# A change to a kernel

A Trainium2 kernel in Tile. Each change is traced through the code before it is run; then its result is given, and at the end why.

## The inputs

From the reference program:

~~~python
kernel_name = 'mk_conv_attn_hybrid_d2_conv_nchw256_b1f00c'
~~~

The reference program's inputs, by name, type and shape:

~~~text
x: float32 [4, 256, 64, 64]
L0_conv_w_in: float32 [256, 256]
L0_conv_w_out: float32 [256, 256]
L0_conv_w_gate: float32 [256, 256]
L0_conv_b_gate: float32 [256]
L0_conv_ln_g: float32 [256]
L0_conv_ln_b: float32 [256]
L0_conv_m_in_w: float32 [1024, 256]
L0_conv_m_conv_w: float32 [512, 4]
L0_conv_m_conv_b: float32 [512]
L0_conv_m_xproj_w: float32 [48, 512]
L0_conv_m_dt_w: float32 [512, 16]
L0_conv_m_dt_b: float32 [512]
L0_conv_m_Alog: float32 [512, 16]
L0_conv_m_D: float32 [512]
L0_conv_m_out_w: float32 [256, 512]
L1_attn_W_in: float32 [1160, 256]
L1_attn_conv_w: float32 [640, 4]
L1_attn_conv_b: float32 [640]
L1_attn_dt_bias: float32 [8]
L1_attn_A_log: float32 [8]
L1_attn_Dp: float32 [8]
L1_attn_gnorm_w: float32 [512]
L1_attn_norm_w: float32 [256]
L1_attn_W_out: float32 [256, 512]
L1_ffn_gate_w: float32 [256, 8]
L1_ffn_gate_b: float32 [8]
L1_ffn_w1: float32 [8, 256, 1024]
L1_ffn_b1: float32 [8, 1024]
L1_ffn_w2: float32 [8, 1024, 256]
L1_ffn_b2: float32 [8, 256]
~~~

## The kernel

This version passes the check below. Parts that the changes do not touch are left out, as marked.

~~~python
from bisect import insort
from contextlib import ExitStack
from heapq import heappop, heappush
import numpy as np
import concourse.bass as bass
import concourse.tile as tile
from concourse import mybir
from concourse.masks import make_identity
from concourse._compat import with_exitstack
F32 = mybir.dt.float32
U32 = mybir.dt.uint32
AF = mybir.ActivationFunctionType
ALU = mybir.AluOpType
AX = mybir.AxisListType
PSUM = bass.MemoryType.PSUM
DRAM = bass.MemoryType.DRAM
P = 128
T = 256
Q = 128
NS = T // Q
C = 256
DI = 512
KC = C // P
KD = DI // P
NST = 16
SQ = 4
R = P // SQ
NG = DI // R
DTR = 16
NH = 8
HD = 64
N2 = 64
TAPS = 4
DTK = 32
NE = 8
FF = 1024
KF = FF // P
FRONT0 = -25
# ... lines 39 to 45 stand in the diff
    @property
    def shape(self):
        return self.like.shape
    def _then(self, step, like, box=None):
        return Part(self.root, self.steps + (step,), like, box or self.box)
    def __getitem__(self, key):
# ... lines 52 to 64 left out
    def to_broadcast(self, shape):
        return self._then(lambda t: t.to_broadcast(shape), np.broadcast_to(self.like, shape))
    def partition_broadcast(self, n):
        return self._then(lambda t: t.partition_broadcast(n), np.broadcast_to(self.like[None], (n, *self.like.shape)))
    def rearrange(self, how, **sizes):
        return self._then(lambda t: t.rearrange(how, **sizes), self.like)
# ... lines 71 to 95 left out
        self.seq, self.engine, self.slot, self.step = seq, engine, slot, step
        self.calls, self.weight, self.lag = [], 0.0, 0.0
# ... lines 98 to 103 left out
class Plan:
# ... lines 105 to 112 left out
    def tile(self, make, shape, ring, depth, psum=False):
        return Part(Root(ring, depth, make, psum), (), np.broadcast_to(np.float32(0), shape), None)
    def fixed(self, ap):
# ... lines 116 to 118 left out
    def slot(self, n, step=0):
        self.now, self.step = n + step, step
    def note(self, engine, weight, f, args, kw, outs, ins, join=None, lag=0.0, port=False, ride=False):
        op = self.ops[-1] if join is not None and self.open == (join, self.now) else None
        if op is None:
            op = Op(len(self.ops), engine, self.now, self.step)
            self.ops.append(op)
        self.open = (join, self.now) if join is not None else None
        op.calls.append((f, args, kw))
        op.weight += weight
        op.lag = max(op.lag, lag)
        op.port, op.ride = op.port or port, op.ride or ride
        for parts, writes in ((ins, False), (outs, True)):
            for p in parts:
                if not isinstance(p, Part):
                    continue
                root = p.root
                if root not in op.roots:
                    op.roots.append(root)
                    root.left += 1
                    root.first = root.first or op
                for other, wrote, box in root.seen:
                    if other is not op and (writes or wrote) and p.meets(box):
                        op.deps.add(other)
                if writes and p.box is None:
                    root.seen.clear()
                root.seen.append((op, writes, p.box))
        return op
    @staticmethod
    def width(p):
        n = 1
        for d in p.shape[1:]:
            n *= d
        return n
    @staticmethod
    def on_sbuf(p):
# ... lines 155 to 164 stand in the diff
        self.note("ACT", w, self.nc.scalar.activation, (out, src, func), kw, (out,), (src, *kw.values()))
    def copy(self, out, src):
        self.note("ACT", 0.2 + self.width(out) / 1200, self.nc.scalar.copy, (out, src), {}, (out,), (src,))
    def acts(self, weight, calls):
        key = object()
        for f, args, out, src in calls:
            self.note("ACT", weight, f, args, {}, (out,) if out is not None else (), (src,), join=key)
    def dve(self, name, *args, **kw):
        out, *rest = (*args, *kw.values())
        tensors = [a for a in rest if isinstance(a, Part) or hasattr(a, "ap")]
        n = max(self.width(a) for a in (out, *tensors))
        port = len([a for a in tensors if self.on_sbuf(a) and self.width(a) > 1]) > 1
        if name == "tensor_tensor_scan":
            n, port = 2 * n, False
        op = self.note("DVE", 0.14 + n / 960, getattr(self.nc.vector, name), args, kw, (out,), rest, port=port)
        op.scan = name == "tensor_tensor_scan"
# ... lines 181 to 187 stand in the diff
        f = (self.nc.scalar if engine == "ACT" else self.nc.sync).dma_start
        self.note(engine, 0.47, f, (out, src), {}, (out, also), (src,), lag=lag)
    def scatter(self, out, rows, src, bound):
        def f(out, rows, src):
            return self.nc.gpsimd.indirect_dma_start(
                out=out,
                out_offset=bass.IndirectOffsetOnAxis(ap=rows, axis=0),
                in_=src,
                in_offset=None,
# ... lines 197 to 203 stand in the diff
            op.missing = len(op.deps)
            for d in op.deps:
                d.users.append(op)
            op.ready = 0.0
        waiting = {e: [] for e in engines}
        could = {e: [] for e in engines}
        free = dict.fromkeys(engines, 0.0)
        port = {"DVE": 0.0, "POOL": 0.0}
        rings, queues, events = {}, {}, [0.0]
        for op in sorted(self.ops, key=lambda o: (o.slot, o.seq), reverse=True):
# ... lines 214 to 216 left out
        for op in self.ops:
            if not op.missing:
                heappush(waiting[op.engine], (0.0, op.seq, op))
# ... lines 220 to 231 left out
        while done < len(self.ops):
# ... lines 233 to 238 left out
            for e in engines:
# ... lines 240 to 263 left out
                if e == "DVE":
                    scan = op if op.scan else None
                    before, last = last, op
# ... lines 267 to 275 left out
                for u in op.users:
# ... lines 277 to 281 left out
                    if not u.missing:
                        heappush(waiting[u.engine], (u.ready, u.seq, u))
# ... lines 284 to 298 left out
def tile_conv_attn_hybrid(ctx: ExitStack, tc: tile.TileContext, a: dict, out: bass.AP, cap: int, st: int):
    nc = tc.nc
    mm = nc.tensor.matmul
    act = nc.scalar.activation
    tt = nc.vector.tensor_tensor
    ts = nc.vector.tensor_scalar
    x = a["x"]
    NB, _, L = x.shape
    NCH = L // T
    NT = NB * L
    NSLOT = NE * cap
    names = iter(range(10**9))
    def nm(s):
        return f"{s}_{next(names)}"
    const = ctx.enter_context(tc.tile_pool(name="const", bufs=1))
    dram1 = ctx.enter_context(tc.tile_pool(name="dram1", bufs=1, space=DRAM))
    tok_d = dram1.tile([NT, C], F32, name="tok_d")
    buf_d = dram1.tile([NSLOT + st, ROW], F32, name="buf_d")
    ident = const.tile([P, P], F32, name="ident")
# ... lines 318 to 324 left out
    one_c = column(1.0)
    eps5_c = column(1e-5)
    EPS = 1.1920928955078125e-07
    epsb_c = column(EPS * 1e-5)
    def mixers(es):
        wp = es.enter_context(tc.tile_pool(name="weights", bufs=1))
        dram2 = es.enter_context(tc.tile_pool(name="dram2", bufs=3, space=DRAM))
        wk = es.enter_context(tc.tile_pool(name="work", bufs=1))
        pw = es.enter_context(tc.tile_pool(name="pw", bufs=1, space=PSUM))
        pu = es.enter_context(tc.tile_pool(name="pu", bufs=1, space=PSUM))
        py_p = es.enter_context(tc.tile_pool(name="py", bufs=1, space=PSUM))
        def load(name, eng=nc.sync):
            src = a[name]
            t = wp.tile(list(src.shape), F32, name=f"w_{name}", tag=f"w_{name}")
            eng.dma_start(t, src)
            return t
        def bank_a():
            return pw.tile([P, 512], F32, name=nm("bank_a"), tag="a", bufs=2)
        w_in = load("w_in")
        w_gate = load("w_gate")
        b_gate = load("b_gate")
        ln_g = load("ln_g")
        ln_b = load("ln_b")
        m_in = load("m_in_w")
        m_cw = load("m_conv_w")
        m_cb = load("m_conv_b")
        m_xp = load("m_xproj_w")
        m_dtw = load("m_dt_w")
        dt_one = load("dt_one")
        neg_a0 = load("m_Alog")
        m_d = load("m_D")
        m_out = load("m_out_w")
# ... lines 357 to 363 stand in the diff
        s_cbbc = load("conv_b_bc", nc.scalar)
        s_dtb = load("dt_bias", nc.scalar)
        neg_a1 = load("A_log", nc.scalar)
# ... lines 367 to 373 stand in the diff
        ts(neg_a1, neg_a1, -1.0, None, ALU.mult)
# ... lines 375 to 381 stand in the diff
            return t
        mean_c = filled(1.0 / C, [P, P], "mean_c")
        ones = filled(1.0, [P, P], "ones")
        def mask(name, base, cm, step):
            t = wp.tile([P, P], F32, name=name, tag=name)
            nc.gpsimd.affine_select(
                out=t, in_=ones, pattern=[[step, P]], compare_op=ALU.is_ge, fill=0.0, base=base, channel_multiplier=cm
# ... lines 389 to 395 stand in the diff
            t = wp.tile([rows, n, rows], F32, name=name, tag=name)
# ... lines 397 to 403 stand in the diff
        tt(sum4, ident[:, :R], ident[:, R : 2 * R], ALU.add)
        for i in range(2, SQ):
            tt(sum4, sum4, ident[:, i * R : (i + 1) * R], ALU.add)
        def taps(scales, name):
            t = wp.tile([P, NG, R], F32, name=name, tag=name)
            for g in range(NG):
                nc.gpsimd.tensor_scalar(t[:, g], sum4, scales[:, g : g + 1], None, ALU.mult)
# ... lines 411 to 413 left out
        pt_s = bank_a()
        w_nat = wk.tile([P, KC, C], F32, name="w_nat", tag="sq", bufs=1)
# ... lines 416 to 421 left out
        pt_s = bank_a()
# ... lines 423 to 431 left out
        nc.scalar.copy(w_gate, pt_s.rearrange("p (k g) -> p k g", k=KC))
        w_cen = wp.tile([P, KC, C], F32, name="w_cen", tag="w_cen")
        w_mean = wp.tile([P, KC], F32, name="w_mean", tag="w_mean")
        for k in range(KC):
            nc.vector.tensor_reduce(w_mean[:, k : k + 1], w_in[:, k], AX.X, ALU.add)
        ts(w_mean, w_mean, -1.0 / C, None, ALU.mult)
        for k in range(KC):
            ts(w_cen[:, k], w_in[:, k], w_mean[:, k : k + 1], None, ALU.add)
        w_res = w_in
# ... lines 441 to 446 stand in the diff
            for k in range(KC):
                mm(pt_s[:, o : o + 1], m_in[:, k, o * P : (o + 1) * P], ln_b[:, k : k + 1], start=k == 0, stop=k == KC - 1)
        nc.scalar.copy(m_inb, pt_s[:, : 2 * KD])
        for k in range(KC):
            ts(m_in[:, k], m_in[:, k], ln_g[:, k : k + 1], None, ALU.mult)
        g_cen = g_w
        pt_s = bank_a()
        for k in range(KC):
# ... lines 455 to 460 stand in the diff
        nc.gpsimd.iota(
            base_slot, pattern=[[cap, NE]], base=0, channel_multiplier=0, allow_small_or_imprecise_dtypes=True
        )
        n_slots = wp.tile([P, NS], F32, name="n_slots", tag="n_slots")
# ... lines 465 to 471 stand in the diff
        )
        SETS = "natural_log_exp_and_others"
        nc.scalar.preload_act_table_set(SETS)
        r = Plan(tc)
        def work(shape, tag, bufs=1):
            return r.tile(lambda: wk.tile(shape, F32, name=nm(tag), tag=tag, bufs=bufs), shape, tag, bufs)
        def bank(pool, tag, bufs):
            def get(*shape):
                make = lambda: pool.tile([P, *shape], F32, name=nm(tag), tag=tag, bufs=bufs)
                return r.tile(make, [P, *shape], tag, bufs, psum=True)
            return get
        bank_a, bank_b, bank_c = bank(pw, "a", 2), bank(pw, "b", 1), bank(pw, "c", 2)
        bank_u = bank(pu, "ub", 1)
        bank_y = bank(py_p, "py", 1)
        def scratch(shape, tag):
            return r.tile(lambda: dram2.tile(shape, F32, name=nm(tag), tag=tag), shape, tag, 3)
        dests = r.fixed(dest_all)
        routed = r.fixed(buf_d)
        def load_x(k_, tag):
# ... lines 491 to 498 stand in the diff
            r.act(dst, src, AF.Ln, bias=eps, scale=scale)
            r.act(dst, dst, AF.Exp, scale=-0.5)
        def over_channels(t):
            return t[:, None, :].to_broadcast([P, KC, T])
        def halo(raw, tag, first):
            if first:
                r.gps("memset", raw[:, :, : TAPS - 1], 0.0)
            else:
                r.gps("tensor_copy", raw[:, :, : TAPS - 1], carry[tag])
        def keep(raw, tag):
            tail = work([raw.shape[0], raw.shape[1], TAPS - 1], f"tail_{tag}", 2)
            r.gps("tensor_copy", tail, raw[:, :, T:])
# ... lines 511 to 517 left out
        def tapped(d, j):
            t = work([P, SQ, T], "raw4", 3)
            for k in range(TAPS):
                r.dma(
                    "SP",
                    t[k * R : (k + 1) * R],
                    d[j * SQ : (j + 1) * SQ, :, k : k + T].rearrange("g c l -> c g l"),
                )
            return t
        def convolve(raw4, weights, j, dst, bias, get):
            pi = get(T)
            for i in range(SQ):
                r.mm(pi[i * R : (i + 1) * R], weights[:, j * SQ + i], raw4[:, i], start=True, stop=True)
            r.act(dst, pi, AF.Identity, bias=bias[:, j : j + 1])
# ... lines 532 to 540 stand in the diff
            xin = load_x(k_, "xin")
            k_.at(FRONT0 + 1)
            pc = bank_a(KC, T)
            for m in range(KC):
                for k in range(KC):
                    r.mm(pc[:, m], w_cen[:, k, m * P : (m + 1) * P], xin[:, k], start=k == 0, stop=k == KC - 1)
            sq = work([P, KC, T], "sq", 1)
            r.act(sq, pc, AF.Square)
            k_.pre0 = pre0 = work([P, KC + 2 * KD, T], "pre0")
            pg = bank_a(KC, T)
# ... lines 551 to 556 left out
            pv = bank_a(T)
            for k in range(KC):
                r.mm(pv, mean_c, sq[:, k], start=k == 0, stop=k == KC - 1)
            rstd = work([P, T], "rstd", 2)
# ... lines 561 to 565 left out
            for half in range(2):
                k_.at(FRONT0 + 3 + half)
                for mp in range(2):
# ... lines 569 to 574 left out
                    for m in range(2):
                        j = mp * 2 + m
                        o = half * KD + j
                        dst = raw[:, j, TAPS - 1 :] if half == 0 else pre0[:, KC + j]
                        r.act(dst, pi[:, m], AF.Identity, bias=m_inb[:, o : o + 1])
# ... lines 580 to 582 left out
            for j in range(KD):
                k_.at(FRONT0 + 5 + j)
                part = tapped(d, j)
                k_.at(FRONT0 + 7 + j)
                convolve(part, taps_m, j, pre0[:, KC + KD + j], m_cb, bank_a)
        def mid0(k_):
            pre0 = k_.pre0
# ... lines 590 to 610 stand in the diff
            dt = work([P, KD, T], "mid", 3)
            for mp in range(2):
                pp = bank_a(2, T)
                for m in range(2):
                    j = mp * 2 + m
                    r.mm(pp[:, m], m_dtw[:, j * P : (j + 1) * P], dbl[: DTR + 1], start=True, stop=True)
                r.act(e[:, mp * 2 : mp * 2 + 2], pp, AF.Abs)
                r.act(dt[:, mp * 2 : mp * 2 + 2], pp, AF.Relu)
            k_.at(MID0 + 3)
            r.act(e, e, AF.Exp, scale=-1.0)
            r.act(w, e, AF.Identity, bias=one_c)
# ... lines 622 to 642 left out
        def scan(k_):
# ... lines 644 to 646 left out
            for f in range(SQ):
                k_.at(f - AHEAD)
                t = work([P, 2, T], "bc4", SQ + 1)
                for q in range(SQ):
                    for s in range(2):
                        r.dma("SP", t[q * R : (q + 1) * R, s], k_.bc_d[s, f * SQ + q, :].partition_broadcast(R))
                bc4.append(t)
            for j in range(KD):
                both = []
                for name, src in (("dt4", k_.dt_d), ("u4", k_.u_d)):
                    k_.at(j * SQ - AHEAD)
                    t = work([P, SQ, T], name, 2)
                    for q in range(SQ):
                        r.dma(
                            "SP", t[q * R : (q + 1) * R], src[j * SQ : (j + 1) * SQ].rearrange("g c l -> c g l")
# ... lines 662 to 672 stand in the diff
                    r.gps("tensor_tensor", e0, e0, k_.prev.hlast[:, sl], ALU.mult)
                for f in range(SQ):
                    u = j * SQ + f
                    bc = bc4[f]
                    k_.at(u - 1)
                    da = decay_tile()
                    for q in range(SQ):
                        r.act(da[:, q, 1:], dt4[:, q, 1:], AF.Exp, scale=neg_a0[:, j * SQ + q, f : f + 1])
                    k_.at(u)
                    ub = bank_u(SQ, T)
                    r.tt(ub, u4, bc[:, 0, None, :].to_broadcast([P, SQ, T]), ALU.mult)
                    if later:
                        r.tt(ub[:, :, 0], ub[:, :, 0], e0[:, :, f], ALU.add)
                    h = work([P, SQ, T], "h", 3)
                    r.dve("tensor_tensor_scan", h.flat(), da.flat(), ub.flat(), 0.0, ALU.mult, ALU.add)
                    k_.at(u + 1)
                    r.copy(k_.hlast[:, sl, f], h[:, :, T - 1])
                    p = work([P, SQ, T], "p", 2)
                    r.gps("tensor_tensor", p, h, bc[:, 1, None, :].to_broadcast([P, SQ, T]), ALU.mult, ride=True)
                    k_.at(u + 2)
# ... lines 693 to 712 stand in the diff
            z = work([P, KC, T], "z")
            r.dma("SP", z, k_.z_d.rearrange("k p l -> p k l"))
            k_.at(TAIL)
            po = bank_b(KC, T)
# ... lines 717 to 758 stand in the diff
            halo(rbc, "rbc", first)
            k_.at(TAIL + 4)
            for mp in range(2):
                pi = bank_b(2, T)
                for m in range(2):
                    o = DI + (mp * 2 + m) * P
                    for k in range(KC):
                        r.mm(pi[:, m], s_in[:, k, o : o + P], xn[:, k], start=k == 0, stop=k == KC - 1)
                r.copy(raw[:, mp * 2 : mp * 2 + 2, TAPS - 1 :], pi)
            keep(raw, "raw1")
            d = to_taps(raw, "raw1_d")
            k_.at(TAIL + 5)
            pi = bank_b(T)
            o = 2 * DI
            for k in range(KC):
                r.mm(pi, s_in[:, k, o : o + P], xn[:, k], start=k == 0, stop=k == KC - 1)
# ... lines 775 to 788 stand in the diff
                pi = bank_b(2, T)
                for m in range(2):
                    o = (mp * 2 + m) * P
                    for k in range(KC):
                        r.mm(pi[:, m], s_in[:, k, o : o + P], xn[:, k], start=k == 0, stop=k == KC - 1)
                r.copy(pre1[:, mp * 2 : mp * 2 + 2], pi)
            k_.at(TAIL + 6)
            e = work([P, NS, NH], "de", 2)
            w = work([P, NS, NH], "dw", 2)
            r.act(e, v, AF.Abs)
            r.act(e, e, AF.Exp, scale=-1.0)
            r.act(w, e, AF.Identity, bias=one_c)
# ... lines 801 to 820 left out
        def ssd(k_):
            sz = k_.pre1[:, :KD]
# ... lines 823 to 839 left out
            for s in range(NS):
# ... lines 841 to 876 left out
                po = bank_c(KD, Q)
# ... lines 878 to 887 left out
                r.tt(sz[:, :, sl], sz[:, :, sl], po, ALU.mult)
                ph = bank_c(hh, HD)
# ... lines 890 to 892 left out
                r.tt(new, state, hend[:, :, None].to_broadcast([P, hh, HD]), ALU.mult)
                r.tt(new, new, ph, ALU.add)
                carry["state"] = new
            k_.at(SSD + 7)
            k_.sq = work([P, KD, T], "cum")
            r.act(k_.sq, sz, AF.Square)
        def back1(k_):
# ... lines 900 to 941 stand in the diff
                return t[:, :, None].to_broadcast([P, NS, NE])
            def along(t):
                return t[:, None].to_broadcast([P, NS, NE])
            ex = small("ex")
            r.tt(ex, pl, rstd.to_broadcast([P, NS, NE]), ALU.mult)
            r.tt(ex, ex, along(g_b), ALU.add)
            red = work([P, 5, NS], "red", 2)
            top, den, best, pos, slot = (red[:, i] for i in range(5))
            r.dve("tensor_reduce", top, ex, AX.X, ALU.max)
            r.tt(ex, ex, per(top), ALU.subtract)
            hot = work([P, NS, NE], "hot", 2)
            r.dve("scalar_tensor_tensor", hot, ex, 0.0, along(rank), ALU.is_equal, ALU.mult)
            r.act(ex, ex, AF.Exp)
            k_.at(BACK + 3)
# ... lines 956 to 962 stand in the diff
                r.gps("memset", seen[:, 0], 0.0)
            else:
                r.gps("tensor_tensor", seen[:, 0], carry["seen"][:, NS - 1], carry["hot"][:, NS - 1], ALU.add)
            for s in range(1, NS):
# ... lines 967 to 985 stand in the diff
        n_clear = 16
        for i in range(n_clear):
            r.slot(2 * i)
            k = NSLOT // n_clear // P
            dst = buf_d[i * P * k : (i + 1) * P * k, :].rearrange("(p k) w -> p k w", p=P)
            r.dma("SP", dst, blank[:, None].to_broadcast([P, k, ROW]), lag=12.0, also=routed)
        dst = buf_d[NSLOT:].rearrange("(p k) w -> p k w", p=P)
        r.dma("SP", dst, blank[:, None].to_broadcast([P, st // P, ROW]), lag=12.0, also=routed)
        lag = 2
        for i in range(len(chunks) + lag):
            one = chunks[i] if i < len(chunks) else None
            two = chunks[i - lag] if i >= lag else None
            if one:
                front0(one)
            todo = []
            if one:
                one.at(MID0)
                todo.append(one.pre0)
            if two:
                two.at(SSD - 1)
# ... lines 1006 to 1012 stand in the diff
            if one:
                for stage in (mid0, scan, tail0, front1):
                    stage(one)
            if two:
                ssd(two)
                back1(two)
        seen = work([P, NS, NE], "seen", 2)
        r.gps("tensor_tensor", seen[:, 0], carry["seen"][:, NS - 1], carry["hot"][:, NS - 1], ALU.add)
        total = bank_c(NE)
        r.mm(total, ones, seen[:, 0], start=True, stop=True)
        r.copy(r.fixed(counts), total)
        r.issue()
    def experts(es):
        wp = es.enter_context(tc.tile_pool(name="expert_w", bufs=3))
        wk = es.enter_context(tc.tile_pool(name="expert_work", bufs=2))
        pt_p = es.enter_context(tc.tile_pool(name="pt", bufs=2, space=PSUM))
        ph_p = es.enter_context(tc.tile_pool(name="ph", bufs=4, space=PSUM))
        po_p = es.enter_context(tc.tile_pool(name="po", bufs=2, space=PSUM))
# ... lines 1031 to 1034 left out
        def line(shape, name, dt=F32):
            return cp.tile([P, *shape], dt, name=name, tag=name)
        def iota(shape, name, pattern, cm=0):
# ... lines 1038 to 1042 left out
        one = line([NE], "one")
# ... lines 1044 to 1079 left out
        W1, W2 = KC * FF, KF * C
        for i in range(nblk):
            w = wp.tile([P, W1 + W2 + KF + C], F32, name=nm("w"), tag="w")
            gather(w, a["w_exp"], w_at[:, i : i + 1], NE * P)
            w1 = w[:, :W1].rearrange("p (k f) -> p k f", k=KC)
            w2 = w[:, W1 : W1 + W2].rearrange("p (k d) -> p k d", k=KF)
            b1 = w[:, W1 + W2 : W1 + W2 + KF]
            b2 = w[:, W1 + W2 + KF :]
            rows = wk.tile([P, nj, ROW], F32, name=nm("rows"), tag="rows", bufs=4)
            for j in range(nj):
# ... lines 1090 to 1098 stand in the diff
                for j in range(nj):
                    nc.tensor.transpose(pt[:, k, j * P : (j + 1) * P], tn[:, j, k * P : (k + 1) * P], ident)
            nc.vector.tensor_copy(xt, pt)
            hid = wk.tile([P, KF, st], F32, name=nm("hid"), tag="hid")
            for f in range(KF):
                ph = ph_p.tile([P, st], F32, name=nm("ph"), tag="ph")
                for k in range(KC):
                    mm(ph, w1[:, k, f * P : (f + 1) * P], xt[:, k], start=k == 0, stop=k == KC - 1)
                if f % 4 != 3:
                    act(hid[:, f], ph, AF.Relu, bias=b1[:, f : f + 1])
                else:
                    ts(hid[:, f], ph, b1[:, f : f + 1], 0.0, ALU.add, ALU.max)
            y = wk.tile([P, nj, C], F32, name=nm("y"), tag="y")
            fixed = wk.tile([P, nj, C], F32, name=nm("fixed"), tag="fixed")
            ok = wk.tile([P, nj, C], U32, name=nm("ok"), tag="ok", bufs=1)
            po = po_p.tile([P, nj, C], F32, name=nm("po"), tag="po")
            for j in range(nj):
                for f in range(KF):
# ... lines 1117 to 1129 stand in the diff
                    out_offset=bass.IndirectOffsetOnAxis(ap=number[:, j : j + 1], axis=0),
                    in_=fixed[:, j],
                    in_offset=None,
                    bounds_check=NT - 1,
                    oob_is_err=False,
                )
    def turn(es):
        wk = es.enter_context(tc.tile_pool(name="out_work", bufs=6))
        pt_p = es.enter_context(tc.tile_pool(name="out_ps", bufs=6, space=PSUM))
        W = 512
        nj = W // P
        for b in range(NB):
            for c in range(L // W):
                i = b * L + c * W
                rows = wk.tile([P, nj, C], F32, name=nm("outrows"), tag="outrows")
                nc.sync.dma_start(rows, tok_d[i : i + W].rearrange("(j p) d -> p j d", p=P))
                o = wk.tile([P, KC, W], F32, name=nm("o"), tag="o")
                for k in range(KC):
                    pt = pt_p.tile([P, W], F32, name=nm("pto"), tag="pto")
# ... lines 1149 to 1174 left out
    at = {k[8:]: np.asarray(v) for k, v in i.items() if k.startswith("L1_attn_")}
# ... lines 1176 to 1218 left out
def kernel(**inputs):
# ... lines 1220 to 1224 left out
    cap = max(1, math.ceil(1.25 * nb * hh * ww / NE))
    nc = bacc.Bacc("TRN2", target_bir_lowering=False, num_devices=1)
    arrays, args = {}, {}
    for name, v in given.items():
        arrays[f"in_{name}_dram"] = v
        args[name] = nc.dram_tensor(
# ... lines 1231 to 1237 left out
~~~

## The check

Each version is built for the chip and then run in the instruction-level simulator with its race detector on. The run must end, and the outputs must be finite and agree with the reference within bounds. A version can fail by a data race, a semaphore race, a deadlock, NaN or inf, wrong values, a read of memory that it has not written, or a refusal by the build. The simulator fills memory that was never written with NaN and refuses most reads of bytes that still belong to an earlier tile. Tile gives a tile its slot at its first write; tiles of one tag take their slots in the order in which the code first writes them, while other ready work may be reordered; a deadlock over slots is found when the kernel is built.

## Change 1, to the kernel above

~~~diff
--- before.py
+++ after.py
@@ -39,7 +39,9 @@
 MID0 = -16
 TAIL, SSD, BACK = 18, 29, 37
 AHEAD = 4
-ROW = C + 4
+SHIFT = {}
+TOK = 4
+ROW = TOK + C
 class Part:
     def __init__(self, root, steps, like, box):
         self.root, self.steps, self.like, self.box = root, steps, like, box
@@ -155,10 +157,10 @@
         return not (isinstance(p, Part) and p.root.psum) and not isinstance(p, (int, float)) and p is not None
     def mm(self, out, left, right, **kw):
         rows, n = out.shape[0], self.width(right)
-        w = max(0.3, n / 600) if rows > 64 else max(0.2, n / 1000) if rows > 32 else max(0.2, n / 1100)
+        w = max(0.24, n / 550) if rows > 64 else max(0.16, n / 900) if rows > 32 else max(0.15, n / 1500)
         self.note("PE", w, self.nc.tensor.matmul, (out, left, right), kw, (out,), (left, right), join=out.root)
     def transpose(self, out, src, ident):
-        w = 0.06 + 0.1 * src.shape[0] / P
+        w = 0.08 + 0.1 * src.shape[0] / P
         self.note("PE", w, self.nc.tensor.transpose, (out, src, ident), {}, (out,), (src,), join=out.root)
     def act(self, out, src, func, **kw):
         w = 0.2 + self.width(out) / 1200
@@ -181,7 +183,7 @@
     def tt(self, out, a, b, op):
         self.dve("tensor_tensor", out, a, b, op)
     def gps(self, name, *args, ride=False):
-        w = 0.17 + self.width(args[0]) * 2.1e-3
+        w = 0.3 + self.width(args[0]) * 2.02e-3
         f = getattr(self.nc.gpsimd, name)
         self.note("POOL", w, f, args, {}, (args[0],), args[1:], port=True, ride=ride)
     def dma(self, engine, out, src, lag=4.5, also=None):
@@ -197,7 +199,7 @@
                 bounds_check=bound,
                 oob_is_err=False,
             )
-        self.note("POOL", 1.0, f, (out, rows, src), {}, (out,), (rows, src), lag=4.0)
+        self.note("POOL", 1.8, f, (out, rows, src), {}, (out,), (rows, src), lag=4.0)
     def order(self):
         engines = ("PE", "DVE", "ACT", "POOL", "SP")
         for op in self.ops:
@@ -357,7 +359,8 @@
         w_out = load("w_out")
         act(neg_a0, neg_a0, AF.Exp)
         ts(neg_a0, neg_a0, -1.0, None, ALU.mult)
-        s_in = load("W_in", nc.scalar)
+        s_in = wp.tile([P, KC, 2 * DI + 2 * N2 + NH + NE], F32, name="w_W_in", tag="w_W_in")
+        nc.scalar.dma_start(s_in[:, :, :-NE], a["W_in"])
         s_cw = load("conv_w", nc.scalar)
         s_cb = load("conv_b", nc.scalar)
         s_cwbc = load("conv_w_bc", nc.scalar)
@@ -367,7 +370,8 @@
         s_d = load("Dp", nc.scalar)
         s_gn = load("gnorm_w", nc.scalar)
         s_nw = load("norm_w", nc.scalar)
-        s_out = load("W_out", nc.scalar)
+        s_out = wp.tile([P, KD, C + NE], F32, name="w_W_out", tag="w_W_out")
+        nc.scalar.dma_start(s_out[:, :, :C], a["W_out"])
         g_w = load("gate_w", nc.scalar)
         g_b = load("gate_b", nc.scalar)
         act(neg_a1, neg_a1, AF.Exp)
@@ -375,7 +379,7 @@
         for k in range(KC):
             ts(s_in[:, k], s_in[:, k], s_nw[:, k : k + 1], None, ALU.mult)
         for k in range(KD):
-            ts(s_out[:, k], s_out[:, k], s_gn[:, k : k + 1], None, ALU.mult)
+            ts(s_out[:, k, :C], s_out[:, k, :C], s_gn[:, k : k + 1], None, ALU.mult)
         def filled(value, shape, name):
             t = wp.tile(shape, F32, name=name, tag=name)
             nc.gpsimd.memset(t, value)
@@ -389,7 +393,6 @@
             )
             return t
         upto = mask("upto", 0, -1, 1)
-        before = mask("before", -1, -1, 1)
         after = mask("after", -1, 1, -1)
         def diagonal(scales, name):
             rows, n = scales.shape
@@ -397,7 +400,6 @@
             for i in range(n):
                 nc.gpsimd.tensor_scalar(t[:, i], ident[:rows, :rows], scales[:, i : i + 1], None, ALU.mult)
             return t
-        diag_d0 = diagonal(m_d, "diag_d0")
         diag_d1 = diagonal(s_d, "diag_d1")
         diag_bc = diagonal(s_cwbc, "diag_bc")
         sum4 = wp.tile([P, R], F32, name="sum4", tag="sum4")
@@ -441,6 +443,7 @@
         for k in range(KC):
             blk = w_res[:, k, k * P : (k + 1) * P]
             tt(blk, blk, ident, ALU.add)
+        ts(w_out, w_out, 0.5, None, ALU.mult)
         m_inb = wp.tile([P, 2 * KD], F32, name="m_inb", tag="m_inb")
         pt_s = bank_a()
         for o in range(2 * KD):
@@ -455,6 +458,19 @@
             mm(pt_s[:, :NE], mean_c, g_w[:, k], start=k == 0, stop=k == KC - 1)
         for k in range(KC):
             tt(g_cen[:, k], g_w[:, k], pt_s[:, :NE], ALU.subtract)
+        nc.scalar.copy(s_in[:, :, -NE:], g_cen)
+        for k in range(KD):
+            pt_s = bank_a()
+            for m in range(KC):
+                nc.tensor.transpose(pt_s[:, m * P : (m + 1) * P], s_out[:, k, m * P : (m + 1) * P], ident)
+            turned = wk.tile([P, KC, P], F32, name=nm("turned"), tag="sq", bufs=1)
+            nc.scalar.copy(turned, pt_s[:, :C].rearrange("p (m l) -> p m l", m=KC))
+            pt_s = bank_a()
+            for m in range(KC):
+                mm(pt_s[:, :NE], turned[:, m], g_cen[:, m], start=m == 0, stop=m == KC - 1)
+            nc.scalar.copy(s_out[:, k, C:], pt_s[:, :NE])
+        py = py_p.tile([P, 512], F32, name="py0", tag="py", bufs=1)
+        mm(py, ident, s_in[:, 0, :512], start=True, stop=True)
         rank = wp.tile([P, NE], F32, name="rank", tag="rank")
         nc.gpsimd.iota(rank, pattern=[[-1, NE]], base=NE, channel_multiplier=0, allow_small_or_imprecise_dtypes=True)
         base_slot = wp.tile([P, NE], F32, name="base_slot", tag="base_slot")
@@ -465,7 +481,7 @@
         nc.gpsimd.memset(n_slots, float(NSLOT))
         blank = wp.tile([P, ROW], F32, name="blank", tag="blank")
         nc.gpsimd.memset(blank, 0.0)
-        nc.gpsimd.memset(blank[:, C + 3 :], float(NT))
+        nc.gpsimd.memset(blank[:, 3:TOK], float(NT))
         number = wp.tile([P, NS], F32, name="number", tag="number")
         nc.gpsimd.iota(
             number, pattern=[[P, NS]], base=0, channel_multiplier=1, allow_small_or_imprecise_dtypes=True
@@ -491,8 +507,11 @@
             xin = work([P, KC, T], tag)
             r.dma("SP", xin, x[k_.b].rearrange("(k p) l -> p k l", p=P)[:, :, k_.c * T : (k_.c + 1) * T])
             return xin
-        def silus(*tiles):
+        def half_tanh(t):
+            return nc.scalar.activation(t, t, AF.Tanh, scale=0.5)
+        def silus(*tiles, gates=0):
             calls = [(nc.scalar.activation, (t, t, AF.Silu), t, t) for t in tiles]
+            calls += [(half_tanh, (t[:, :KC],), t[:, :KC], t[:, :KC]) for t in tiles[:gates]]
             calls.append((nc.scalar.preload_act_table_set, (SETS,), None, None))
             r.acts(sum(0.2 + Plan.width(t) / 1200 for t in tiles) / len(calls) + 2.6 / len(calls), calls)
         def inv_sqrt(dst, src, eps, scale=1.0):
@@ -532,9 +551,10 @@
         carry = {}
         class Chunk:
             def __init__(self, i, b, c):
-                self.i, self.b, self.c = i, b, c
+                self.i, self.b, self.c, self.nth = i, b, c, -1
             def at(self, n):
-                r.slot(self.i * NST, n)
+                self.nth += 1
+                r.slot(self.i * NST, n + SHIFT.get(self.nth, 0.0))
         def front0(k_):
             first = k_.c == 0
             k_.at(FRONT0)
@@ -590,21 +610,17 @@
             xs = pre0[:, KC + KD :]
             k_.gx_d = scratch([2 * KD, P, T], "gx_d")
             r.dma("ACT", k_.gx_d.rearrange("k p l -> p k l"), pre0[:, KC:])
+            k_.z_d = scratch([KC, P, T], "z_d")
+            r.dma("ACT", k_.z_d.rearrange("k p l -> p k l"), pre0[:, :KC])
             k_.at(MID0 + 1)
             rows = DTK + 2 * NST
             pd = bank_a(T)
             for k in range(KD):
                 r.mm(pd[:rows], m_xp[:, k], xs[:, k], start=k == 0, stop=k == KD - 1)
-            z = pre0[:, :KC]
-            r.act(z, z, AF.Exp, scale=-1.0)
             dbl = work([rows, T], "dbl")
             r.act(dbl, pd[:rows], AF.Identity, bias=dt_one)
             k_.bc_d = scratch([2, NST, T], "bc_d")
             r.dma("ACT", k_.bc_d.rearrange("s n l -> (s n) l"), dbl[DTK:rows])
-            r.act(z, z, AF.Ln, bias=one_c)
-            r.act(z, z, AF.Exp, scale=-1.0)
-            k_.z_d = scratch([KC, P, T], "z_d")
-            r.dma("ACT", k_.z_d.rearrange("k p l -> p k l"), z)
             k_.at(MID0 + 2)
             e = work([P, KD, T], "mid", 3)
             w = work([P, KD, T], "mid", 3)
@@ -662,11 +678,13 @@
                         )
                     both.append(t)
                 dt4, u4 = both
-                gx = work([P, 2, T], "gx", 2)
-                r.dma("SP", gx, k_.gx_d.rearrange("(s j) p l -> j p s l", s=2)[j])
+                if j % 2 == 0:
+                    gx = work([P, 2, 2, T], "gx", 2)
+                    for s in range(2):
+                        r.dma("SP", gx[:, s], k_.gx_d[s * KD + j : s * KD + j + 2].rearrange("j p l -> p j l"))
                 sl = slice(j * SQ, (j + 1) * SQ)
+                k_.at(j * SQ - 1)
                 if later:
-                    k_.at(j * SQ - 1)
                     e0 = work([P, SQ, SQ], "e0", 2)
                     r.gps("tensor_tensor", e0, neg_a0[:, sl], dt4[:, :, 0:1].to_broadcast([P, SQ, SQ]), ALU.mult)
                     r.act(e0, e0, AF.Exp)
@@ -693,20 +711,22 @@
                     if f == 0:
                         if j % 2 == 0:
                             py = bank_y(2, T)
-                        r.mm(py[:, j % 2], diag_d0[:, j], gx[:, 1], start=True, stop=False, skip_group_check=True)
+                            for i in range(2):
+                                r.act(py[:, i], gx[:, 1, i], AF.Copy, scale=m_d[:, j + i : j + i + 1])
                     for i in range(SQ):
                         r.mm(
                             py[i * R : (i + 1) * R, j % 2],
                             sum4,
                             p[:, i],
                             start=False,
-                            stop=f == SQ - 1 and i == SQ - 1,
+                            stop=j % 2 == 1 and f == SQ - 1 and i == SQ - 1,
                             skip_group_check=True,
                         )
                     r.open = None
                 if j == 0:
                     k_.g = work([P, KD, T], "g0")
-                r.tt(k_.g[:, j], gx[:, 0], py[:, j % 2], ALU.mult)
+                if j % 2 == 1:
+                    r.tt(k_.g[:, j - 1 : j + 1], gx[:, 0], py, ALU.mult)
         def tail0(k_):
             k_.at(TAIL - AHEAD)
             xin = load_x(k_, "xtail")
@@ -717,42 +737,56 @@
             for m in range(KC):
                 for k in range(KD):
                     r.mm(po[:, m], m_out[:, k, m * P : (m + 1) * P], k_.g[:, k], start=k == 0, stop=k == KD - 1)
-            r.tt(z, z, po, ALU.mult)
+            r.dve("scalar_tensor_tensor", z, z, 1.0, po, ALU.add, ALU.mult)
             k_.at(TAIL + 1)
-            po = bank_b(KC, T)
-            for m in range(KC):
+            k_.x1 = x1 = bank_b(NS, C)
+            for s in range(NS):
+                toks = slice(s * Q, (s + 1) * Q)
                 for k in range(KC):
-                    r.mm(po[:, m], w_res[:, k, m * P : (m + 1) * P], xin[:, k], start=k == 0, stop=False)
+                    r.mm(x1[:, s], xin[:, k, toks], w_res[:, k], start=k == 0, stop=False)
                 for k in range(KC):
-                    r.mm(po[:, m], w_out[:, k, m * P : (m + 1) * P], z[:, k], start=False, stop=k == KC - 1)
-            k_.x1 = x1 = z
-            r.copy(x1, po)
+                    r.mm(x1[:, s], z[:, k, toks], w_out[:, k], start=False, stop=k == KC - 1)
         def front1(k_):
             first = k_.c == 0
             x1 = k_.x1
+            stats = work([P, NS, nc.vector.BN_STATS_DIM], "stats", 2)
+            mv = work([P, NS, nc.vector.BN_AGGR_DIM], "mv", 2)
+            for s in range(NS):
+                r.dve("bn_stats", out=stats[:, s], in_=x1[:, s])
+                r.dve("bn_aggr", out=mv[:, s], in_=stats[:, s])
             k_.at(TAIL + 2)
-            pm = bank_b(T)
+            logs = work([P, 2, NS], "logs", 2)
+            scale = work([P, 2, NS], "scale", 2)
+            shift = work([P, 2, NS], "shift", 2)
+            ratio = work([P, NS], "ratio", 2)
+            r.act(logs[:, 0], mv[:, :, 1], AF.Ln, bias=epsb_c, scale=1.0 + EPS)
+            r.act(logs[:, 1], mv[:, :, 1], AF.Ln, bias=eps5_c)
+            r.act(scale, logs, AF.Exp, scale=-0.5)
+            r.dve(
+                "scalar_tensor_tensor",
+                shift,
+                mv[:, None, :, 0].to_broadcast([P, 2, NS]),
+                -1.0,
+                scale,
+                ALU.mult,
+                ALU.mult,
+            )
+            r.act(ratio, logs[:, 0], AF.Exp, scale=0.5)
+            xn1 = work([P, NS, C], "xn1")
+            for s in range(NS):
+                r.act(xn1[:, s], x1[:, s], AF.Identity, scale=scale[:, 0, s : s + 1], bias=shift[:, 0, s : s + 1])
+            r.act(scale[:, 1], scale[:, 1], AF.Identity, bias=one_c)
+            k_.res = res = work([P, NS, C + NE], "res1", 2)
+            for s in range(NS):
+                r.act(res[:, s, :C], x1[:, s], AF.Identity, scale=scale[:, 1, s : s + 1], bias=shift[:, 1, s : s + 1])
+            k_.at(TAIL + 3)
+            pt = bank_b(KC, T)
             for k in range(KC):
-                r.mm(pm, mean_c, x1[:, k], start=k == 0, stop=k == KC - 1)
-            xc = work([P, KC, T], "xc1")
-            r.tt(xc, x1, pm[:, None, :].to_broadcast([P, KC, T]), ALU.subtract)
-            sq = work([P, KC, T], "sq", 1)
-            r.act(sq, xc, AF.Square)
-            k_.at(TAIL + 3)
-            pv = bank_b(T)
-            for k in range(KC):
-                r.mm(pv, mean_c, sq[:, k], start=k == 0, stop=k == KC - 1)
-            rboth = work([P, T], "rstd", 2)
-            rstd = work([P, T], "rstd", 2)
-            r.act(rboth, pv, AF.Ln, bias=epsb_c, scale=1.0 + EPS)
-            r.act(rstd, pv, AF.Ln, bias=eps5_c)
-            r.act(rboth, rboth, AF.Exp, scale=-0.5)
-            r.act(rstd, rstd, AF.Exp, scale=-0.5)
+                for s in range(NS):
+                    r.transpose(pt[:, k, s * Q : (s + 1) * Q], xn1[:, s, k * P : (k + 1) * P], ident)
             xn = work([P, KC, T], "t")
-            r.tt(xn, xc, over_channels(rboth), ALU.mult)
-            k_.res = res = work([P, KC, T], "res1", 2)
-            r.tt(res, xc, over_channels(rstd), ALU.mult)
-            r.tt(res, res, x1, ALU.add)
+            r.copy(xn, pt)
+            r.tt(ratio, ratio, scale[:, 1], ALU.mult)
             raw = work([P, KD, TAPS - 1 + T], "raw")
             rbc = work([P, 1, TAPS - 1 + T], "rbc")
             halo(raw, "raw1", first)
@@ -775,14 +809,15 @@
             r.copy(rbc[:, 0, TAPS - 1 :], pi)
             keep(rbc, "rbc")
             o = 2 * DI + 2 * N2
-            pd = bank_b(NS, NH)
+            pd = bank_b(NS, NH + NE)
             for s in range(NS):
                 for k in range(KC):
                     r.mm(
-                        pd[:, s], xn[:, k, s * Q : (s + 1) * Q], s_in[:, k, o : o + NH], start=k == 0, stop=k == KC - 1
+                        pd[:, s], xn[:, k, s * Q : (s + 1) * Q], s_in[:, k, o:], start=k == 0, stop=k == KC - 1
                     )
             v = work([P, NS, NH], "dv", 2)
-            r.tt(v, pd, s_dtb[:, None].to_broadcast([P, NS, NH]), ALU.add)
+            r.tt(v, pd[:, :, :NH], s_dtb[:, None].to_broadcast([P, NS, NH]), ALU.add)
+            r.tt(res[:, :, C:], pd[:, :, NH:], ratio[:, :, None].to_broadcast([P, NS, NE]), ALU.mult)
             k_.pre1 = pre1 = work([P, 2 * KD, T], "pre1")
             for mp in range(2):
                 k_.at(TAIL + 6 + mp)
@@ -900,42 +935,34 @@
             b, c = k_.b, k_.c
             sz = k_.pre1[:, :KD]
             k_.at(BACK)
-            pm = bank_c(T)
-            for k in range(KD):
-                r.mm(pm, mean_c, k_.sq[:, k], start=k == 0, stop=k == KD - 1)
-            rr = work([P, T], "rstd", 2)
+            pm = bank_c(NS)
+            for s in range(NS):
+                for k in range(KD):
+                    r.mm(
+                        pm[:, s : s + 1], k_.sq[:, k, s * Q : (s + 1) * Q], mean_c[:, :1], start=k == 0, stop=k == KD - 1
+                    )
+            rr = work([P, NS], "rr", 2)
             inv_sqrt(rr, pm, eps5_c, scale=C / DI)
-            po = bank_c(KC, T)
-            for m in range(KC):
+            i0 = (b * L + c * T) // P
+            row = work([P, NS, ROW + NE], "row")
+            for s in range(NS):
+                po = bank_c(C + NE)
                 for k in range(KD):
-                    r.mm(po[:, m], s_out[:, k, m * P : (m + 1) * P], sz[:, k], start=k == 0, stop=k == KD - 1)
-            t2 = work([P, KC, T], "t2")
-            r.tt(t2, po, over_channels(rr), ALU.mult)
-            r.tt(t2, t2, k_.res, ALU.add)
+                    r.mm(po, sz[:, k, s * Q : (s + 1) * Q], s_out[:, k], start=k == 0, stop=k == KD - 1)
+                r.dve("scalar_tensor_tensor", row[:, s, TOK:], po, rr[:, s : s + 1], k_.res[:, s], ALU.mult, ALU.add)
             k_.at(BACK + 1)
-            pr = bank_c(NS, C)
-            for s in range(NS):
-                for k in range(KC):
-                    r.transpose(pr[:, s, k * P : (k + 1) * P], t2[:, k, s * Q : (s + 1) * Q], ident)
-            pl = bank_c(NS, NE)
-            for s in range(NS):
-                for k in range(KC):
-                    r.mm(pl[:, s], t2[:, k, s * Q : (s + 1) * Q], g_cen[:, k], start=k == 0, stop=k == KC - 1)
-            i0 = (b * L + c * T) // P
-            row = work([P, NS, ROW], "row")
-            for s in range(NS):
-                r.copy(row[:, s, :C], pr[:, s])
-            r.dma("SP", tok_d[i0 * P : i0 * P + T].rearrange("(s p) d -> p s d", p=P), row[:, :, :C])
-            r.gps("tensor_scalar", row[:, :, C + 3], number, float(i0 * P), None, ALU.add)
+            pl = row[:, :, ROW:]
+            r.dma("SP", tok_d[i0 * P : i0 * P + T].rearrange("(s p) d -> p s d", p=P), row[:, :, TOK:ROW])
+            r.gps("tensor_scalar", row[:, :, 3], number, float(i0 * P), None, ALU.add)
             stats = work([P, NS, nc.vector.BN_STATS_DIM], "stats", 2)
             mv = work([P, NS, nc.vector.BN_AGGR_DIM], "mv", 2)
             for s in range(NS):
-                r.dve("bn_stats", out=stats[:, s], in_=pr[:, s])
+                r.dve("bn_stats", out=stats[:, s], in_=row[:, s, TOK:ROW])
                 r.dve("bn_aggr", out=mv[:, s], in_=stats[:, s])
-            rstd = row[:, :, C + 1 : C + 2]
+            rstd = row[:, :, 1:2]
             inv_sqrt(rstd, mv[:, :, 1:2], eps5_c)
             k_.at(BACK + 2)
-            r.dve("scalar_tensor_tensor", row[:, :, C + 2 : C + 3], mv[:, :, 0:1], -1.0, rstd, ALU.mult, ALU.mult)
+            r.dve("scalar_tensor_tensor", row[:, :, 2:3], mv[:, :, 0:1], -1.0, rstd, ALU.mult, ALU.mult)
             def small(tag):
                 return work([P, NS, NE], tag, 2)
             def per(t):
@@ -956,7 +983,7 @@
             r.dve("tensor_reduce", best, hot, AX.X, ALU.max)
             r.tt(hot, hot, per(best), ALU.is_equal)
             r.dve("tensor_reduce", den, ex, AX.X, ALU.add)
-            r.dve("reciprocal", row[:, :, C], den)
+            r.dve("reciprocal", row[:, :, 0], den)
             k_.at(BACK + 4)
             seen = small("seen")
             if k_.i == 0:
@@ -967,19 +994,19 @@
                 r.gps("tensor_tensor", seen[:, s], seen[:, s - 1], hot[:, s - 1], ALU.add)
             carry["seen"], carry["hot"] = seen, hot
             pp = bank_c(NS, NE)
-            r.mm(pp, before, hot, start=True, stop=False)
+            r.mm(pp, upto, hot, start=True, stop=False)
             r.mm(pp, ones, seen, start=False, stop=True)
             k_.at(BACK + 5)
             r.tt(ex, hot, pp, ALU.mult)
             r.dve("tensor_reduce", pos, ex, AX.X, ALU.add)
             r.tt(ex, hot, along(base_slot), ALU.mult)
             r.dve("tensor_reduce", slot, ex, AX.X, ALU.add)
-            r.dve("scalar_tensor_tensor", slot, slot, float(-NSLOT), pos, ALU.add, ALU.add)
-            r.dve("scalar_tensor_tensor", slot, pos, float(cap), slot, ALU.is_lt, ALU.mult)
+            r.dve("scalar_tensor_tensor", slot, slot, float(-NSLOT - 1), pos, ALU.add, ALU.add)
+            r.dve("scalar_tensor_tensor", slot, pos, float(cap), slot, ALU.is_le, ALU.mult)
             r.tt(dests[:, i0 : i0 + NS], slot, n_slots, ALU.add)
             k_.at(BACK + 6)
             for s in range(NS):
-                r.scatter(routed, dests[:, i0 + s : i0 + s + 1], row[:, s], NSLOT - 1)
+                r.scatter(routed, dests[:, i0 + s : i0 + s + 1], row[:, s, :ROW], NSLOT - 1)
         chunks = [Chunk(b * NCH + c, b, c) for b in range(NB) for c in range(NCH)]
         for k_, prev in zip(chunks[1:], chunks):
             k_.prev = prev
@@ -1006,7 +1033,7 @@
                 todo += [two.pre1, two.bcs]
             if one:
                 one.at(MID0)
-                silus(one.pre0)
+                silus(one.pre0, gates=1)
             if two:
                 two.at(SSD - 1)
                 silus(two.pre1, two.bcs)
@@ -1090,9 +1117,9 @@
                 gather(rows[:, j], buf_d, row_at[:, i, j : j + 1], NSLOT + st)
             tn = wk.tile([P, nj, C], F32, name=nm("tn"), tag="tn")
             for j in range(nj):
-                act(tn[:, j], rows[:, j, :C], AF.Identity, scale=rows[:, j, C + 1 : C + 2], bias=rows[:, j, C + 2 : C + 3])
+                act(tn[:, j], rows[:, j, TOK:], AF.Identity, scale=rows[:, j, 1:2], bias=rows[:, j, 2:3])
             number = wk.tile([P, nj], U32, name=nm("number"), tag="number", bufs=4)
-            nc.vector.tensor_copy(number, rows[:, :, C + 3])
+            nc.vector.tensor_copy(number, rows[:, :, 3])
             xt = wk.tile([P, KC, st], F32, name=nm("xt"), tag="xt")
             pt = pt_p.tile([P, KC, st], F32, name=nm("pt"), tag="pt")
             for k in range(KC):
@@ -1117,13 +1144,13 @@
                     mm(po[:, j], hid[:, f, j * P : (j + 1) * P], w2[:, f], start=f == 0, stop=f == KF - 1)
             tt(y, po, b2[:, None].to_broadcast([P, nj, C]), ALU.add)
             for j in range(nj):
-                act(y[:, j], y[:, j], AF.Copy, scale=rows[:, j, C : C + 1])
+                act(y[:, j], y[:, j], AF.Copy, scale=rows[:, j, 0:1])
             ts(fixed, y, -1e4, 1e4, ALU.max, ALU.min)
             ts(ok, y, 0.0, 0.0, ALU.mult, ALU.is_equal)
             nc.vector.copy_predicated(fixed, ok, y)
             tt(ok, y, y, ALU.not_equal)
             nc.vector.copy_predicated(fixed, ok, zero[:, None].to_broadcast([P, nj, C]))
-            tt(fixed, fixed, rows[:, :, :C], ALU.add)
+            tt(fixed, fixed, rows[:, :, TOK:], ALU.add)
             for j in range(nj):
                 nc.gpsimd.indirect_dma_start(
                     out=tok_d,
~~~

### Trace

1. Inventory, in diff order.
 - Constants: `ROW = TOK + C`, so the four routing columns move to the front of a row; `SHIFT` is empty.
 - Weights of `mm`, `transpose`, `gps` and `scatter` change, which alters planner order.
 - `s_in` becomes a `[P, KC, 2*DI+2*N2+NH+NE]` tile and `s_out` becomes `[P, KD, C+NE]`, each loaded by a partial DMA.
 - The norm scaling of `s_out` is narrowed to `:C`.
 - `before` and `diag_d0` go away.
 - `w_out` is halved; `g_cen` is copied into `s_in`, and W_out·g_cen into `s_out`; a `py0` matmul is added on tag "py".
 - `blank` uses `3:TOK`.
 - `silus` gains `half_tanh`; the sigmoid in `mid0` goes.
 - `gx` covers two j; `py` is seeded by ACT; `k_.g` is written once per pair.
 - `tail0`/`front1` keep x1 token-major in bank b, with `bn_stats`, `xn1`, and transposes into `xn`.
 - The dt matmul carries NE extra columns.
 - `back1` writes `row` directly; ranks become inclusive.
 - `experts` uses the new columns.

2. Row layout. ROW = 260 as before. Columns are 0 = 1/den, 1 = rstd, 2 = -mean*rstd, 3 = number, and 4..259 the token. `blank` is zeroed, then column 3 gets NT. The experts read `rows[:, j, TOK:]`, `1:2`, `2:3`, `3` and `0:1`, which matches. The scatter sends `row[:, s, :ROW]`, 260 columns, all written. Consistent.

3. The widened `s_in`. Width is 1024 + 128 + 8 + 8 = 1168. The only load is `nc.scalar.dma_start(s_in[:, :, :-NE], a["W_in"])`, which writes columns 0..1159 for each k. Columns 1160..1167 get their first intended value from `nc.scalar.copy(s_in[:, :, -NE:], g_cen)`. Does anything read them between those two lines?

4. The context lines in the scaling hunk say `for k in range(KC):` / `ts(s_in[:, k], s_in[:, k], s_nw[:, k : k + 1], None, ALU.mult)`. For k = 0 the input is all 1168 columns of row block 0; for k = 1, all 1168 of block 1. Two trips, each reading eight columns that no DMA wrote. The sibling loop was narrowed to `s_out[:, k, :C]`; this one was not.
 Could an earlier write cover them? The tile is allocated directly before the load, with tag `w_W_in` in `wp` (bufs=1), so no earlier tile of that tag exists. Between load and scaling the printed lines are loads of other weights, `act(neg_a1, ...)` and its scaling; none names `s_in`. The copy of `g_cen` stands after the scaling, and must also wait for it, as a write to bytes that `ts` writes. Hence on every schedule VectorE reads 8 × 2 never-written fp32 values per partition. In the simulator they hold the NaN fill, and only later are they overwritten with `g_cen`, so the output need not show it; the read itself is the fault.

5. `s_out`: the DMA fills `:C`, the scaling uses `:C`, and the transposes read `m * P : (m + 1) * P` for m = 0, 1, ending at 256. `copy(s_out[:, k, C:], ...)` fills the tail before `back1` reads `s_out[:, k]`. Clean there.

6. `py` accumulation without `start=True`. ACT seeds `py[:, i]`, then every matmul has `start=False`. Are the written-bits set? `mm(py, ident, s_in[:, 0, :512], start=True, stop=True)` covers 512 columns and 128 partitions of the only "py" slot, reading initialised columns. The Trainium skill's PSUM page states that ScalarE writes neither set nor clear the bits, and that a flagless matmul adds where the bit is set. No later printed matmul on that tag uses start, so each pair (j = 0,1 and j = 2,3) adds onto D·x. This closes.

7. `gx`: for s = 0 rows j..j+1 of `gx_d` hold gates, and for s = 1 rows KD+j.. hold xs; j = 2 takes 2,3 and 6,7. The product `k_.g[:, j-1:j+1]` is `[P,2,T]` against `gx[:, 0]` and `py`, with equal shapes. One VectorE operand is PSUM, which is allowed.

8. Gate: sigmoid(v) = 0.5(1 + tanh(v/2)). The tanh stays on `pre0[:, :KC]` after Silu, as the old exp chain did; `(z + 1) * po` and the halved `w_out` supply the rest. Algebra holds.

9. x1 in bank b: `[P,2,256]` is 2 KiB. The s = 1 start clears bits, but s = 0 is already complete. Its last readers (`bn_stats`, `xn1`, `res`) precede `pt = bank_b(...)` in code, so bufs=1 makes no visible cycle. `shift` reads `scale` before `scale[:, 1]` gains 1; the WAR edge orders them.

10. Logits: `g_cen` columns sum to zero, so res·g_cen = xn·g_cen · (1+rstd)/rboth, which is `ratio`. The STT writes 264 columns into `row[:, s, TOK:]`, whose width is 264. PSUM `po` of 264 columns fits a bank.

11. Ranks: `upto` counts the token itself, so pos is one greater; `-NSLOT - 1` and `is_le` compensate. For pos = cap the token is kept, as pos = cap-1 under `is_lt` was.

12. Weighing. The scaling of `s_in` over its full width is certain and happens in the setup, before any chunk. Everything else traced agrees. Whether it surfaces as an unwritten read or as NaN on the way, the cause is the unwritten columns 1160..1167; the forecast is a refused read of memory that was never written.

Verdict before the run: it reads memory that it has not written, or goes out of bounds (chance of passing: 10 in 100).

### Result

The version read memory that it had not written, or went out of bounds.

~~~text
RuntimeError: Attempt to read data for sbuf tensor w_W_in_126 (id: 27) accessed memory that's partially uninitialized
~~~

## Trying a fix

Step 4 found this fault. The tensor `w_W_in_126` is the widened `s_in`, tag `w_W_in`, and the partly uninitialized bytes are columns 1160 to 1167, which the scaling reads. The repair here is to limit that scaling to the loaded columns, as was already done for `s_out`.

~~~diff
--- before.py
+++ after.py
@@ -378,5 +378,5 @@
         ts(neg_a1, neg_a1, -1.0, None, ALU.mult)
         for k in range(KC):
-            ts(s_in[:, k], s_in[:, k], s_nw[:, k : k + 1], None, ALU.mult)
+            ts(s_in[:, k, :-NE], s_in[:, k, :-NE], s_nw[:, k : k + 1], None, ALU.mult)
         for k in range(KD):
             ts(s_out[:, k, :C], s_out[:, k, :C], s_gn[:, k : k + 1], None, ALU.mult)
~~~

The scaling now reads and writes exactly the 1160 columns per block that the DMA fills. The last eight are first written by the copy of `g_cen`, which must stay unscaled by `norm_w`, and are read only later. No tile or count changes. The remaining risk is a fault that the setup stop hid: the seeded accumulation in `py`, the bank b lifetimes, or the logit algebra. Steps 6, 9 and 10 hold, so a pass is likely. Chance of passing: 87 in 100.

The patched version passed the check.

The run confirms that narrowing the scaling to `:-NE` removes the refused read. It also shows that `py`, bank b and the logits hid no second fault from this check. The patched version was not run on a chip. The patch cures the fault: the unwritten columns are no longer read, no order is added, and no part of the change or overlap is given up. The printed lines show no other place to mend.

## Why change 1 failed

A VectorE read like this scaling's is refused when any byte of it was never written, even if the result is overwritten later; that rule comes from the check and the message. Before the change, `load("W_in", nc.scalar)` gave the tile its source's shape and filled all of it, so the same scaling line was safe. By the code, a chip would scale leftover bytes, then overwrite them with `g_cen` before a matmul uses them, so only the checker objects (not run on a chip).

The trace in hindsight. The forecast before the run was right, and step 4 decided it. The row layout, 264 columns and inclusive ranks recount from the printed lines. Step 6 on `py` and step 9 on bank b rest on printed lines only. The message settles the hedge in step 12 between an unwritten read and NaN; the pass of the patched version clears the remaining places in the simulator only.

To carry over. When a tile is widened to hold extra columns that are filled later, check every whole-tile access between the partial load and that fill, especially in-place scalings whose text the change leaves alone.
